# A change to a kernel

A Trainium2 kernel in Tile for eight cores. Each change is traced through the code before it is run; then its result is given, and at the end why.

## The inputs

From the reference program:

~~~python
kernel_name = 'mk_flamingo_gated_d1_seqx_r4_ab5aec'
~~~

The reference program's inputs, by name, type and shape, before any split over the cores:

~~~text
x: bfloat16 [4, 512, 512]
ctx_2048: bfloat16 [4, 1024, 512]
g_xattn: bfloat16 [1]
g_ffn: bfloat16 [1]
L0_xattn_wq: bfloat16 [512, 512]
L0_xattn_bq: bfloat16 [512]
L0_xattn_wkv: bfloat16 [1024, 512]
L0_xattn_bkv: bfloat16 [1024]
L0_xattn_wp: bfloat16 [512, 512]
L0_xattn_bp: bfloat16 [512]
L0_ffn_gate_w: bfloat16 [512, 1536]
L0_ffn_up_w: bfloat16 [512, 1536]
L0_ffn_down_w: bfloat16 [1536, 512]
L0_ffn_gate_scale: bfloat16 [1536]
L0_ffn_up_scale: bfloat16 [1536]
L0_ffn_down_scale: bfloat16 [512]
~~~

## The kernel

This version passes the check below.

~~~python
from contextlib import ExitStack
import concourse.bass as bass
from concourse import mybir
from concourse.libnrt import PhysicalAddress, get_dma_mask_from_physical
from concourse.masks import make_identity
from concourse.replica_groups import logical_to_physical_core_id
FP = mybir.dt.float32
BF = mybir.dt.bfloat16
U16 = mybir.dt.uint16
I32 = mybir.dt.int32
ACT = mybir.ActivationFunctionType
ALU = mybir.AluOpType
AX = mybir.AxisListType
PSUM = bass.MemoryType.PSUM
SUM_LO, SUM_HI = 1e-20, 1e25
MAGIC = 12582912.0
SCALE = 1.0 / (32.0 ** 0.5)
ALL8 = ("core_a", "core_b", "hbm")
BATCH = ("core_a", "core_b")
def input_shard_spec():
    return {
        "x": (BATCH, "hbm", None),
        "ctx_2048": (BATCH, "hbm", None),
        "L0_xattn_wq": ("hbm", None),
        "L0_xattn_bq": ("hbm",),
        "L0_xattn_wp": (ALL8, None),
        "L0_ffn_gate_w": (BATCH, "hbm"),
        "L0_ffn_up_w": (BATCH, "hbm"),
        "L0_ffn_down_w": (None, ALL8),
        "L0_ffn_gate_scale": ("hbm",),
        "L0_ffn_up_scale": ("hbm",),
        "L0_ffn_down_scale": (ALL8,),
    }
def _phys(arm, r):
    return logical_to_physical_core_id(arm.logical - arm.logical % 8 + r, arm.node_id_4)
def _target(arm, r):
    ph = _phys(arm, r)
    pa = PhysicalAddress.from_phys(ph, node_id=arm.node_id_4)
    return dict(
        pid=pa.pnc,
        routing_id=pa.rid,
        dma_engine_mask=get_dma_mask_from_physical(arm.pa.phys, ph),
    )
def _count(arm, src, dst):
    return bin(get_dma_mask_from_physical(_phys(arm, src), _phys(arm, dst))).count("1")
def kernel(tc, ins, outs):
    nc = tc.nc
    out = outs[0]
    V, S, G, T = nc.vector, nc.scalar, nc.gpsimd, nc.tensor
    POOL = mybir.EngineType.Pool
    with ExitStack() as st:
        sb = st.enter_context(tc.tile_pool(name="sb", bufs=1))
        wk = st.enter_context(tc.tile_pool(name="wk", bufs=2))
        pp = st.enter_context(tc.tile_pool(name="pp", bufs=4))
        ps = st.enter_context(tc.tile_pool(name="ps", bufs=1, space=PSUM))
        def s_tile():
            return ps.tile([128, 2, 512], FP, tag="s", bufs=2, name="s")
        def b_tile(dt=FP):
            return ps.tile([128, 512] if dt == FP else [128, 1024], dt, tag="b", bufs=3, name="b")
        ctx_sb = sb.tile([128, 4, 512], BF, name="ctx_sb")
        cv = ins["ctx_2048"].rearrange("a (t p) c -> p (a t) c", p=128)
        x_sb = sb.tile([128, 2, 512], BF, name="x_sb")
        xv = ins["x"].rearrange("a (t p) c -> p (a t) c", p=128)
        wq_sb = sb.tile([128, 2, 512], BF, name="wq_sb")
        wkv_sb = sb.tile([128, 4, 512], BF, name="wkv_sb", tag="wkv_sb")
        S.dma_start(out=ctx_sb[:, 0:2], in_=cv[:, 0:2])
        nc.sync.dma_start(out=x_sb[:, 0], in_=xv[:, 0])
        wqv = ins["L0_xattn_wq"].rearrange("(t p) c -> p t c", p=128)
        nc.sync.dma_start(out=wq_sb[:, 0], in_=wqv[:, 0])
        S.dma_start(out=ctx_sb[:, 2:4], in_=cv[:, 2:4])
        spid = nc.sync.partition_id()
        h256 = (spid % 2) * 256
        wkv = ins["L0_xattn_wkv"]
        bkv = ins["L0_xattn_bkv"]
        bk_sb = sb.tile([128, 2], BF, name="bk_sb")
        bq_sb = sb.tile([128, 2], BF, name="bq_sb")
        bv_b = sb.tile([128, 256], BF, name="bv_b")
        bp_b = sb.tile([128, 512], BF, name="bp_b")
        g_b = sb.tile([128, 2], BF, name="g_b")
        wp_sb = sb.tile([64, 512], BF, name="wp_sb")
        gud = sb.tile([128, 2304], BF, name="gud")
        sc_b = sb.tile([128, 1600], BF, name="sc_b")
        nc.sync.dma_start(out=wkv_sb[:, 0:2], in_=wkv[bass.ds(h256, 256), :].rearrange("(t p) c -> p t c", p=128))
        nc.sync.dma_start(out=bk_sb[:], in_=bkv[bass.ds(h256, 256)].rearrange("(t p) -> p t", p=128))
        nc.sync.dma_start(out=bq_sb[:], in_=ins["L0_xattn_bq"].rearrange("(t p) -> p t", p=128))
        nc.sync.dma_start(out=wq_sb[:, 1], in_=wqv[:, 1])
        nc.sync.dma_start(out=wkv_sb[:, 2:4], in_=wkv[bass.ds(h256 + 512, 256), :].rearrange("(t p) c -> p t c", p=128))
        nc.sync.dma_start(out=x_sb[:, 1], in_=xv[:, 1])
        nc.sync.dma_start(out=gud[:, 0:768], in_=ins["L0_ffn_gate_w"][:, :])
        nc.sync.dma_start(out=gud[:, 768:1536], in_=ins["L0_ffn_up_w"][:, :])
        nc.sync.dma_start(out=sc_b[:, 0:768], in_=ins["L0_ffn_gate_scale"][:].partition_broadcast(128))
        nc.sync.dma_start(out=sc_b[:, 768:1536], in_=ins["L0_ffn_up_scale"][:].partition_broadcast(128))
        nc.sync.dma_start(out=wp_sb[:], in_=ins["L0_xattn_wp"][:, :])
        nc.sync.dma_start(out=gud[:, 1536:2304].rearrange("p (c o) -> p c o", c=12),
                          in_=ins["L0_ffn_down_w"].rearrange("(c p) o -> p c o", p=128))
        nc.sync.dma_start(out=sc_b[:, 1536:1600], in_=ins["L0_ffn_down_scale"][:].partition_broadcast(128))
        nc.sync.dma_start(out=g_b[:, 1:2], in_=ins["g_ffn"][:].partition_broadcast(128))
        nc.sync.dma_start(out=g_b[:, 0:1], in_=ins["g_xattn"][:].partition_broadcast(128))
        nc.sync.dma_start(out=bv_b[:], in_=bkv[bass.ds(h256 + 512, 256)].partition_broadcast(128))
        nc.sync.dma_start(out=bp_b[:], in_=ins["L0_xattn_bp"][:].partition_broadcast(128))
        ms = tc.manual_schedule(engines={mybir.EngineType.PE, mybir.EngineType.Activation, mybir.EngineType.DVE, mybir.EngineType.Pool})
        ms.__enter__()
        junk = sb.tile([128, 512], BF, name="junk")
        V.memset(junk[:], 1.0)
        warm = sb.tile([128, 1], FP, name="warm")
        V.memset(warm[:], 0.0)
        S.activation(warm[:], warm[:], ACT.Tanh)
        ident = sb.tile([128, 128], BF, name="ident")
        make_identity(nc, ident[:])
        ones = sb.tile([128, 1], BF, name="ones")
        V.memset(ones[:], 1.0)
        magic = sb.tile([128, 1], FP, name="magic")
        V.memset(magic[:], MAGIC)
        mhalf = sb.tile([128, 1], FP, name="mhalf")
        V.memset(mhalf[:], -0.5)
        tg = sb.tile([128, 2], FP, name="tg")
        bkf = sb.tile([128, 2], FP, name="bkf")
        bqf = sb.tile([128, 2], FP, name="bqf")
        ctxS = sb.tile([128, 4, 512], BF, name="ctxS")
        ctxR = sb.tile([128, 4, 512], BF, name="ctxR")
        xT = [sb.tile([128, 4, 128], BF, name=f"xT{t}") for t in range(2)]
        xR = [sb.tile([128, 4, 128], BF, name=f"xR{t}") for t in range(2)]
        payp = sb.tile([128, 4, 64], BF, name="payp")
        payg = sb.tile([128, 1536], BF, name="payg")
        payd = sb.tile([128, 12, 64], BF, name="payd")
        allp = sb.tile([128, 8, 256], BF, name="allp")
        allg = sb.tile([128, 8, 1536], BF, name="allg")
        alld = sb.tile([128, 8, 768], BF, name="alld")
        oS = [sb.tile([128, 256], BF, name=f"oS{t}") for t in range(2)]
        og = [sb.tile([128, 512], BF, name=f"og{t}") for t in range(2)]
        oR = [o[:, 256:512] for o in og]
        fin = [sb.tile([128, 512], BF, name=f"fin{t}") for t in range(2)]
        land0 = sb.tile([128, 8, 512], BF, name="land0")
        land1 = [sb.tile([128, 8, 256], BF, name=f"land1{t}") for t in range(2)]
        oS2 = [sb.tile([128, 256], BF, name=f"oS2{t}") for t in range(2)]
        og2 = [sb.tile([128, 512], BF, name=f"og2{t}") for t in range(2)]
        oR2 = [o[:, 256:512] for o in og2]
        fin2 = [sb.tile([128, 512], BF, name=f"fin2{t}") for t in range(2)]
        land2 = [sb.tile([128, 8, 512], BF, name=f"land2{t}") for t in range(2)]
        bad1 = sb.tile([1, 16], FP, name="bad1")
        bad8 = sb.tile([1, 8, 16], FP, name="bad8")
        cc = st.enter_context(tc.collective(
            replica_groups=[list(range(8))],
            shared_outs=[ctxR[:], xR[0][:], xR[1][:], allp[:], allg[:], alld[:], oR[0], oR[1],
                         land0[:], land1[0][:], land1[1][:],
                         bad8[:], oR2[0], oR2[1], land2[0][:], land2[1][:]],
            sems=16,
        ))
        s_c, s_x0, s_x1, s_wp, s_wg, s_wd, s_o0, s_o1, s_f0, s_f1, s_f2, s_bad, s_p0, s_p1, s_g0, s_g1 = cc.sems
        def pair_send(dst, src, sem):
            for arm in tc.SwitchCoreId([POOL]):
                me = arm.logical % 8
                cc.remote_dma(dst, src, remote_sem=sem, **_target(arm, me ^ 1))
                cc.wait_inc(sem, _count(arm, me ^ 1, me), acquire=[dst])
        def transpose4(dst, src_blocks, copier):
            n = src_blocks[0].shape[0]
            p = b_tile(BF)
            for k in range(4):
                T.transpose(p[:, k * n:(k + 1) * n], src_blocks[k], ident[:n, :n])
            copier(dst, p[:, 0:4 * n].rearrange("p (k n) -> p k n", k=4))
        def vcopy(o, i):
            V.tensor_copy(o, i)
        def acopy(o, i):
            S.activation(o, i, ACT.Copy)
        def ctx_tile(t):
            transpose4(ctxS[:, :, t * 128:(t + 1) * 128], [ctx_sb[:, t, k * 128:(k + 1) * 128] for k in range(4)], acopy)
        def ln_stats(src, tag):
            stt = wk.tile([128, 6], FP, name=f"st{tag}", tag="bnst")
            V.bn_stats(stt[:], src)
            mv = sb.tile([128, 2], FP, name=f"mv{tag}")
            V.bn_aggr(mv[:], stt[:])
            ve = sb.tile([128, 1], FP, name=f"ve{tag}")
            V.tensor_scalar(ve[:], mv[:, 1:2], 1e-5, None, op0=ALU.add)
            rstd = sb.tile([128, 1], FP, name=f"rstd{tag}")
            G.tensor_tensor(rstd[:], ve[:], mhalf[:], op=ALU.pow)
            return mv[:, 0:1], rstd
        def quant(dst, src, scl, sx, first=None, rest=None):
            rest = rest or V
            n, w = src.shape[0], src.shape[1]
            a = wk.tile([128, 512], FP, name="qa", tag="qa")
            if first is S:
                S.activation(a[:n, :w], src, ACT.Identity, bias=magic[:n], scale=scl)
            else:
                V.tensor_scalar(a[:n, :w], src, scl, MAGIC, op0=ALU.mult, op1=ALU.add)
            b = wk.tile([128, 512], FP, name="qb", tag="qb")
            rest.tensor_scalar(b[:n, :w], a[:n, :w], MAGIC + 127.0, MAGIC - 127.0, op0=ALU.min, op1=ALU.max)
            if sx is None:
                rest.tensor_scalar(dst, b[:n, :w], MAGIC, None, op0=ALU.subtract)
            else:
                rest.tensor_scalar(dst, b[:n, :w], MAGIC, sx, op0=ALU.subtract, op1=ALU.mult)
        xst = {}
        def x_stats(t):
            mean, rstd = ln_stats(x_sb[:, t], f"x{t}")
            xc = wk.tile([128, 512], FP, name="xc", tag="xc")
            V.tensor_scalar(xc[:], x_sb[:, t], mean, None, op0=ALU.subtract)
            am = sb.tile([128, 1], FP, name=f"am{t}")
            V.tensor_reduce(am[:], xc[:], axis=AX.X, op=ALU.max, apply_absolute_value=True)
            xst[t] = rstd, xc, am
        def x_quant(t):
            rstd, xc, am = xst[t]
            sx = sb.tile([128, 1], FP, name=f"sx{t}")
            V.tensor_scalar(sx[:], am[:], rstd[:], 1.0 / 127.0, op0=ALU.mult, op1=ALU.mult)
            V.tensor_scalar(sx[:], sx[:], 1e-8, None, op0=ALU.max)
            iv = sb.tile([128, 1], FP, name=f"iv{t}")
            V.reciprocal(iv[:], sx[:])
            V.tensor_scalar(iv[:], iv[:], rstd[:], None, op0=ALU.mult)
            xd = wk.tile([128, 512], BF, name="xd", tag="xd")
            quant(xd[:], xc[:], iv[:], sx[:])
            xst[t] = xd
        def x_out(t):
            transpose4(xT[t][:], [xst[t][:, k * 128:(k + 1) * 128] for k in range(4)], vcopy)
            pair_send(xR[t][:], xT[t][:], (s_x0, s_x1)[t])
        wqT = sb.tile([128, 4, 256], BF, name="wqT")
        wqs, wqi, wqd = [], [], []
        def wq_stats(j):
            am = sb.tile([128, 1], FP, name=f"wam{j}")
            V.tensor_reduce(am[:], wq_sb[:, j], axis=AX.X, op=ALU.max, apply_absolute_value=True)
            sw = sb.tile([128, 1], FP, name=f"wqs{j}")
            V.tensor_scalar(sw[:], am[:], 1.0 / 127.0, 1e-8, op0=ALU.mult, op1=ALU.max)
            iv = sb.tile([128, 1], FP, name=f"wiv{j}")
            V.reciprocal(iv[:], sw[:])
            wqs.append(sw)
            wqi.append(iv)
        def wq_quant(j, rest):
            wd = sb.tile([128, 512], BF, name=f"wd{j}")
            quant(wd[:], wq_sb[:, j], wqi[j][:], None, S if j == 0 else V, rest)
            wqd.append(wd)
        def wq_out(j):
            transpose4(wqT[:, :, j * 128:(j + 1) * 128], [wqd[j][:, k * 128:(k + 1) * 128] for k in range(4)], vcopy)
        wkvT = sb.tile([128, 4, 512], BF, name="wkvT")
        def wkv_tile(t, copier):
            transpose4(wkvT[:, :, t * 128:(t + 1) * 128], [wkv_sb[:, t, k * 128:(k + 1) * 128] for k in range(4)], copier)
        kT = [sb.tile([128, 1024], BF, name=f"kT{j}") for j in range(2)]
        qT = [sb.tile([128, 4, 128], BF, name=f"qT{j}") for j in range(2)]
        vS = sb.tile([128, 8, 8, 33], BF, name="vS")
        G.memset(vS[:, :, :, 32:33], 1.0)
        def ctx_rhs(half, k):
            return (ctxS, ctxR)[half][:, k, :]
        def k_proj(j, half, act):
            p = b_tile()
            for k in range(4):
                T.matmul(p[:], wkvT[:, k, j * 128:(j + 1) * 128], ctx_rhs(half, k), start=(k == 0), stop=(k == 3))
            o = kT[j][:, half * 512:(half + 1) * 512]
            if act:
                S.activation(o, p[:], ACT.Identity, bias=bkf[:, j:j + 1])
            else:
                V.tensor_scalar(o, p[:], bkf[:, j:j + 1], None, op0=ALU.add)
        def q_proj(j, slot):
            src = (xT[0], xR[0], xR[1], xT[1])[slot]
            p = b_tile()
            for k in range(4):
                T.matmul(p[:, 0:128], wqT[:, k, j * 128:(j + 1) * 128], src[:, k, :], start=(k == 0), stop=(k == 3))
            V.tensor_scalar(qT[j][:, slot, :], p[:, 0:128], wqs[j][:], bqf[:, j:j + 1], op0=ALU.mult, op1=ALU.add)
        def v_proj(kp, act):
            p = b_tile()
            for i in range(2):
                half, kk = kp // 2, (kp % 2) * 2 + i
                for k in range(4):
                    T.matmul(p[:, i * 256:(i + 1) * 256], ctx_rhs(half, k)[:, kk * 128:(kk + 1) * 128], wkvT[:, k, 256:512],
                             start=(k == 0), stop=(k == 3))
            o = vS[:, 2 * kp:2 * kp + 2, :, 0:32]
            i = p[:].rearrange("p (c h d) -> p c h d", c=2, h=8)
            if act:
                S.activation(o, i, ACT.Copy)
            else:
                V.tensor_copy(o, i)
        eb = sb.tile([128, 2304], U16, name="eb")
        em = eb[:].bitcast(BF)
        def prep_exp(lo, hi):
            V.tensor_scalar(eb[:, lo:hi], gud[:, lo:hi].bitcast(U16), 0x7F80, None, op0=ALU.bitwise_and)
            V.tensor_scalar(em[:, lo:hi], em[:, lo:hi], 2.0 ** -6, 1.5 * 2.0 ** 20, op0=ALU.max, op1=ALU.mult)
        def round_e4m3(E, lo, hi):
            t1 = wk.tile([128, 768], FP, name="t1", tag="t1")
            E.tensor_tensor(t1[:], gud[:, lo:hi], em[:, lo:hi], op=ALU.add)
            t2 = wk.tile([128, 768], FP, name="t2", tag="t2")
            E.tensor_tensor(t2[:], t1[:], em[:, lo:hi], op=ALU.subtract)
            return t2
        def bcast(dst, src, sem):
            inc = cc.remote_dma_broadcast_einops(dst[:], src, remote_sem=sem, repeat="R p f -> S p R f")
            cc.wait_inc(sem, inc, acquire=[dst[:]])
        def prep_half(E, lo):
            t2 = round_e4m3(E, lo, lo + 768)
            E.tensor_tensor(payg[:, lo:lo + 768], t2[:], sc_b[:, lo:lo + 768], op=ALU.mult)
        def prep_down():
            t2 = round_e4m3(G, 1536, 2304)
            ds2 = sb.tile([128, 64], FP, name="ds2")
            V.tensor_scalar(ds2[:], sc_b[:, 1536:1600], tg[:, 1:2], 0.5, op0=ALU.mult, op1=ALU.mult)
            G.tensor_tensor(payd[:], t2[:].rearrange("p (k i) -> p k i", k=12),
                            ds2[:].unsqueeze(1).broadcast_to([128, 12, 64]), op=ALU.mult)
        def wp_quant():
            am = sb.tile([64, 1], FP, name="wpam")
            V.tensor_reduce(am[:], wp_sb[:], axis=AX.X, op=ALU.max, apply_absolute_value=True)
            sw = sb.tile([64, 1], FP, name="wps")
            V.tensor_scalar(sw[:], am[:], 1.0 / 127.0, 1e-8, op0=ALU.mult, op1=ALU.max)
            iv = sb.tile([64, 1], FP, name="wpiv")
            V.reciprocal(iv[:], sw[:])
            wd = sb.tile([64, 512], BF, name="wpd", tag="wd0")
            quant(wd[:], wp_sb[:], iv[:], sw[:])
            xst["wp"] = wd
        def wp_out():
            transpose4(payp[:], [xst["wp"][:, k * 128:(k + 1) * 128] for k in range(4)], vcopy)
            bcast(allp, payp[:].rearrange("p k n -> p (k n)"), s_wp)
        def gate_w(k, c, base):
            o = base + (c % 6) * 128
            return allg[:, 2 * k + c // 6, o:o + 128]
        def down_w(c, r0, r1):
            return alld[:, r0:r1, c * 64:(c + 1) * 64]
        tiles = [(sl, hp, half) for sl in range(4) for half in range(2) for hp in range(4)]
        s_of, p_of, o_of = {}, {}, {}
        def qk(n):
            sl, hp, half = tiles[n]
            j, r0 = hp // 2, (hp % 2) * 64
            s = s_tile()
            for kk in range(4):
                for hh in range(2):
                    r = r0 + 32 * hh
                    T.matmul(s[:, hh, kk * 128:(kk + 1) * 128],
                             kT[j][r:r + 32, half * 512 + kk * 128: half * 512 + (kk + 1) * 128],
                             qT[j][r:r + 32, sl, :], start=True, stop=True, tile_position=(r, 0))
            s_of[n] = s
        def ex(n):
            p = pp.tile([128, 2, 512], BF, name="p", tag="p")
            S.activation(p[:], s_of.pop(n)[:], ACT.Exp, scale=SCALE)
            p_of[n] = p
        def o_tile():
            return ps.tile([128, 512], FP, tag="o", bufs=1, name="o")
        def o_view(t):
            return t[:, 0:264].rearrange("p (h d) -> p h d", h=8)
        def dummy(t, cols, start=False):
            w = 512 if start else 128
            for _ in range(cols // w):
                T.matmul(t[:, 512 - w:512], junk[:, 0:128], junk[:, 0:w], start=start, stop=True, skip_group_check=True)
        def scale_rows(dst, op, rc):
            t = wk.tile([128, 256], FP, name="on", tag="on")
            V.tensor_tensor(t[:].rearrange("p (h d) -> p h d", h=8), op[:, :, 0:32],
                            rc.unsqueeze(2).broadcast_to([128, 8, 32]), op=ALU.mult)
            V.tensor_tensor(dst, t[:], bv_b[:], op=ALU.add)
        def pv(n):
            sl, hp, half = tiles[n]
            if n % 8 == 0:
                o_of[sl] = o_tile()
            op, p = o_view(o_of[sl]), p_of.pop(n)
            for hh in range(2):
                for kk in range(4):
                    hd = hp * 2 + hh
                    T.matmul(op[:, hd, :], p[:, hh, kk * 128:(kk + 1) * 128], vS[:, half * 4 + kk, hd, :],
                             start=(n % 8 == 0 and hh == 0 and kk == 0), stop=(half == 1 and kk == 3), skip_group_check=True)
        sums = sb.tile([128, 4, 8], FP, name="sums")
        def bad_send():
            ok = sb.tile([128, 32], FP, name="ok")
            fl = sums[:].rearrange("p s h -> p (s h)")
            V.tensor_scalar(ok[:], fl, SUM_LO, None, op0=ALU.is_ge)
            V.scalar_tensor_tensor(ok[:], fl, SUM_HI, ok[:], op0=ALU.is_le, op1=ALU.mult)
            okm = sb.tile([128, 1], FP, name="okm")
            V.tensor_reduce(okm[:], ok[:], axis=AX.X, op=ALU.min)
            bad = sb.tile([128, 1], BF, name="bad")
            V.tensor_scalar(bad[:], okm[:], -1.0, 1.0, op0=ALU.mult, op1=ALU.add)
            pc = o_tile()
            T.matmul(pc[0:1, 0:1], bad[:], ones[:], start=True, stop=True)
            V.memset(bad1[:], 0.0)
            V.tensor_copy(bad1[:, 0:1], pc[0:1, 0:1])
            inc = cc.remote_dma_broadcast_einops(bad8[:], bad1[:], remote_sem=s_bad, repeat="R p f -> S p R f")
            cc.wait_inc(s_bad, inc, acquire=[bad8[:]])
        def bad_sum():
            nbad = sb.tile([1, 1], I32, name="nbad")
            tot = sb.tile([1, 1], FP, name="tot")
            V.tensor_reduce(tot[:], bad8[:], axis=AX.XY, op=ALU.add)
            V.tensor_copy(nbad[:], tot[:])
            return nbad
        ocs = {}
        def norm_copy(sl):
            oc = ocs[sl] = wk.tile([128, 8, 33], FP, name="oc", tag="oc")
            V.tensor_copy(oc[:], o_view(o_of[sl]))
        def norm(sl, dst):
            oc = ocs[sl]
            rc = wk.tile([128, 8], FP, name="rc", tag="rc")
            V.reciprocal(rc[:], oc[:, :, 32])
            scale_rows(dst, oc, rc[:])
            V.tensor_copy(sums[:, sl, :], oc[:, :, 32])
        wr = {}
        mode = {"tail": False}
        def wp_rel():
            wpr = wr[0] = sb.tile([128, 4, 512], BF, name="wpr", tag="wkv_sb")
            hh = (wr["pid"] % 2) * 128
            src = allp
            for i in range(2):
                for e in range(2):
                    off = (hh + e * 64) if i == 0 else (128 - hh + e * 64)
                    G.tensor_copy(wpr[:, 2 * i + e, :].rearrange("p (r o) -> p r o", r=8), src[:, :, bass.ds(off, 64)])
        def block(t, og, dst, v=""):
            am2 = sb.tile([128, 2], FP, name=f"oam2{v or t}")
            for i in ((0, 1) if t == 0 else (1, 0)):
                V.tensor_reduce(am2[:, i:i + 1], og[:, i * 256:(i + 1) * 256], axis=AX.X, op=ALU.max, apply_absolute_value=True)
                yield 0
            so = sb.tile([128, 1], FP, name=f"so{v or t}")
            V.tensor_tensor(so[:], am2[:, 0:1], am2[:, 1:2], op=ALU.max)
            V.tensor_scalar(so[:], so[:], 1.0 / 127.0, 1e-8, op0=ALU.mult, op1=ALU.max)
            iv = sb.tile([128, 1], FP, name=f"oiv{v or t}")
            V.reciprocal(iv[:], so[:])
            yield 0
            oq = wk.tile([128, 512], BF, name="oq", tag="xd")
            quant(oq[:], og[:], iv[:], None)
            V.tensor_scalar(so[:], so[:], tg[:, 0:1], None, op0=ALU.mult)
            yield 0
            yield 0
            oT = sb.tile([128, 4, 128], BF, name=f"oT{v or t}", tag=f"oT{0 if v else t}")
            transpose4(oT[:], [oq[:, k * 128:(k + 1) * 128] for k in range(4)], vcopy)
            yield 512
            yield 0
            p = b_tile()
            for k in range(4):
                T.matmul(p[:], oT[:, k, :], wr[0][:, k, :], start=(k == 0), stop=(k == 3))
            x1 = sb.tile([128, 512], FP, name=f"x1{v or t}", tag=f"x1{0 if v else t}")
            V.scalar_tensor_tensor(x1[:], p[:], so[:], xb[t][:], op0=ALU.mult, op1=ALU.add)
            mean, rstd = ln_stats(x1[:], f"f{v or t}")
            yield 2048
            yield 0
            xn = wk.tile([128, 512], BF, name="xn", tag="xd")
            V.tensor_scalar(xn[:], x1[:], mean, rstd[:], op0=ALU.subtract, op1=ALU.mult)
            yield 0
            yield 0
            xnT = sb.tile([128, 4, 128], BF, name=f"xnT{v or t}", tag=f"xnT{0 if v else t}")
            transpose4(xnT[:], [xn[:, k * 128:(k + 1) * 128] for k in range(4)], vcopy)
            yield 512
            yield 0
            fu = sb.tile([128, 12, 128], BF, name=f"fu{v or t}", tag=f"fu{0 if v else t}")
            for g in range(3):
                if mode["tail"]:
                    s = ps.tile([128, 512], FP, tag="s", bufs=2, name="sg")
                    pw = (s[:], b_tile()[:])
                else:
                    pw = (b_tile()[:], b_tile()[:])
                for w, base in ((0, 0), (1, 768)):
                    for c4 in range(4):
                        for k in range(4):
                            T.matmul(pw[w][:, c4 * 128:(c4 + 1) * 128], gate_w(k, g * 4 + c4, base), xnT[:, k, :],
                                     start=(k == 0), stop=(k == 3))
                        if c4 == 1 and w == 1:
                            th = wk.tile([128, 512], FP, name="th", tag="qa")
                            S.activation(th[:], pw[0], ACT.Tanh, scale=0.5)
                            tt = wk.tile([128, 512], FP, name="tt", tag="qb")
                            V.scalar_tensor_tensor(tt[:], th[:], 1.0, pw[0], op0=ALU.add, op1=ALU.mult)
                        if c4 == 3 and w == 1:
                            V.tensor_tensor(fu[:, g * 4:(g + 1) * 4, :].rearrange("p c n -> p (c n)"), pw[1], tt[:], op=ALU.mult)
                        yield 512
            nh = 2 if t else 1
            ph = [b_tile() for _ in range(nh)]
            for c0, c1 in (((0, 8), (8, 12)) if t else ((0, 12),)):
                for h in range(nh):
                    cols = slice(h * 512 // nh, (h + 1) * 512 // nh)
                    for c in range(c0, c1):
                        T.matmul(ph[h][:, cols], fu[:, c, :], down_w(c, h * 8 // nh, (h + 1) * 8 // nh), start=(c == 0), stop=(c == 11))
                        if c < 11:
                            yield 512 // nh
                    if c1 == 12:
                        V.tensor_tensor(dst[:, cols], ph[h][:, cols], x1[:, cols], op=ALU.add)
                        yield 1
        def final_send(land, src, sem):
            for arm in tc.SwitchCoreId([POOL]):
                me = arm.logical % 8
                cc.remote_dma(land[:, me, :], src, remote_sem=sem, **_target(arm, 0))
                if me == 0:
                    cc.wait_inc(sem, sum(_count(arm, r, 0) for r in range(8)), acquire=[land[:]])
        def store(land, t, cols):
            with tc.If(spid == 0):
                nc.sync.dma_start(out=out.rearrange("b n c -> (b n) c").rearrange("(r q p) c -> q p r c", r=8, q=2)[t][:, :, cols],
                                  in_=land[:])
        own0, own1 = og[0][:, 0:256], og[1][:, 0:256]
        xb = []
        def run(gens, budget):
            done = 0
            while gens and done < budget:
                c = next(gens[0], None)
                if c is None:
                    gens.pop(0)
                elif c == 0:
                    break
                else:
                    done += c
            return done
        wt = o_tile()
        dummy(wt, 3072, True)
        ctx_tile(0)
        ctx_tile(1)
        x_stats(0)
        wq_stats(0)
        dummy(wt, 512, True)
        ctx_tile(2)
        ctx_tile(3)
        pair_send(ctxR[:], ctxS[:], s_c)
        x_quant(0)
        V.tensor_copy(bkf[:], bk_sb[:])
        V.tensor_copy(bqf[:], bq_sb[:])
        dummy(wt, 1024, True)
        wkv_tile(0, acopy)
        wq_quant(0, V)
        k_proj(0, 0, True)
        wkv_tile(1, acopy)
        x_out(0)
        wq_out(0)
        wkv_tile(2, acopy)
        wkv_tile(3, acopy)
        k_proj(1, 0, True)
        wq_stats(1)
        wq_quant(1, V)
        dummy(wt, 1024, True)
        q_proj(0, 0)
        wq_out(1)
        qk(0)
        qk(1)
        prep_exp(0, 768)
        prep_half(G, 0)
        def late_consts():
            for t in range(2):
                b = sb.tile([128, 512], FP, name=f"xb{t}")
                V.scalar_tensor_tensor(b[:], bp_b[:], tg[:, 0:1], x_sb[:, t], op0=ALU.mult, op1=ALU.add)
                xb.append(b)
        def first(n):
            if n == 0:
                v_proj(0, False)
                prep_exp(768, 1536)
                x_stats(1)
                prep_half(G, 768)
            elif n == 1:
                k_proj(1, 1, True)
                v_proj(1, False)
                x_quant(1)
            elif n == 2:
                S.activation(tg[:], g_b[:], ACT.Tanh)
                v_proj(2, False)
            elif n == 3:
                v_proj(3, False)
                x_out(1)
                bcast(allg, payg[:], s_wg)
            elif n == 4:
                q_proj(0, 1)
                q_proj(1, 1)
                prep_exp(1536, 2304)
                return 1024
            elif n == 5:
                wp_quant()
                prep_down()
            elif n == 8:
                wp_out()
                wr["pid"] = G.partition_id()
                bcast(alld, payd[:].rearrange("p k i -> p (k i)"), s_wd)
                late_consts()
                return 256
            elif n in (11, 12):
                for j in range(2):
                    q_proj(j, n - 9)
                return 1024
            return 0 if n > 4 else 2048
        gens = []
        blk1 = block(1, og[1], fin[1])
        for n in range(34):
            if n < 32:
                ex(n)
            if n == 0:
                k_proj(0, 1, True)
                q_proj(1, 0)
            if n + 2 < 32:
                qk(n + 2)
            m = n - 2
            done = first(n)
            if m >= 0:
                pv(m)
                if m == 16:
                    gens.append(block(0, og[0], fin[0]))
                done += run(gens, 1024 - done)
                dummy(o_of[tiles[m][0]], (1024 if m % 8 == 7 else 768 if m > 25 else 512) - done)
                if m % 8 == 7:
                    norm_copy(m // 8)
                if m == 7:
                    norm(0, own0)
                if m == 15:
                    norm(1, oS[0][:])
                    pair_send(oR[0], oS[0][:], s_o0)
                    wp_rel()
                if m == 25:
                    norm(2, oS[1][:])
                    pair_send(oR[1], oS[1][:], s_o1)
                if m == 29:
                    next(blk1)
        norm(3, own1)
        mode["tail"] = True
        wt = o_tile()
        run(gens, 2560)
        budgets = [2560, 2048, 2048, 1024, 1024, 2560, 2048, 1024, 1024]
        sent = 0
        while True:
            c = next(blk1, None)
            if c is None:
                break
            if c == 0 and budgets:
                want = budgets.pop(0)
                got = run(gens, want)
                if got < want and not gens:
                    dummy(wt, want - got, True)
            if not gens and not sent:
                sent = 1
                final_send(land0, fin[0][:], s_f0)
            if c == 512 and not budgets and sent == 1:
                sent = 2
                bad_send()
            if c == 1:
                if sent == 2:
                    final_send(land1[0], fin[1][:, 0:256], s_f1)
                else:
                    final_send(land1[1], fin[1][:, 256:512], s_f2)
                sent += 1
        nbad = bad_sum()
        store(land0, 0, slice(0, 512))
        store(land1[0], 1, slice(0, 256))
        store(land1[1], 1, slice(256, 512))
        ms.__exit__(None, None, None)
        def exact(sl, dst):
            op = o_view(o_tile())
            for hd in range(8):
                j, r = hd // 4, (hd % 4) * 32
                s = s_tile()
                for half in range(2):
                    T.matmul(s[:, half, :], qT[j][r:r + 32, sl, :], kT[j][r:r + 32, half * 512:(half + 1) * 512],
                             start=True, stop=True, tile_position=(r, 0))
                mx = wk.tile([128, 1], FP, name="mx", tag="mx")
                V.tensor_reduce(mx[:], s[:], axis=AX.XY, op=ALU.max)
                V.tensor_scalar(mx[:], mx[:], -SCALE, None, op0=ALU.mult)
                p = pp.tile([128, 2, 512], BF, name="p", tag="p")
                S.activation(p[:], s[:], ACT.Exp, bias=mx[:], scale=SCALE)
                tp = b_tile(BF)
                for kc in range(8):
                    T.transpose(tp[:, kc * 128:(kc + 1) * 128], p[:, kc // 4, (kc % 4) * 128:(kc % 4 + 1) * 128], ident[:])
                pT = pp.tile([128, 8, 128], BF, name="pT", tag="p")
                V.tensor_copy(pT[:].rearrange("p k q -> p (k q)"), tp[:])
                for kc in range(8):
                    T.matmul(op[:, hd, :], pT[:, kc, :], vS[:, kc, hd, :], start=(kc == 0 and hd == 0), stop=(kc == 7),
                             skip_group_check=True)
            rc = wk.tile([128, 8], FP, name="rc", tag="rc")
            V.reciprocal(rc[:], op[:, :, 32])
            scale_rows(dst, op, rc[:])
        flag = nc.values_load(nbad[0:1, 0:1], min_val=0, max_val=1024)
        with tc.If(flag > 0):
            exact(1, oS2[0][:])
            pair_send(oR2[0], oS2[0][:], s_p0)
            exact(2, oS2[1][:])
            pair_send(oR2[1], oS2[1][:], s_p1)
            exact(0, og2[0][:, 0:256])
            exact(3, og2[1][:, 0:256])
            for t, sem in ((0, s_g0), (1, s_g1)):
                for _ in block(t, og2[t], fin2[t], "x"):
                    pass
                final_send(land2[t], fin2[t][:], sem)
                store(land2[t], t, slice(0, 512))
~~~

## The check

Each version is built for the chip and then run in the instruction-level simulator with its race detector on. The run must end, and the outputs must be finite and agree with the reference within bounds. A version can fail by a data race, a semaphore race, a deadlock, NaN or inf, wrong values, a read of memory that it has not written, or a refusal by the build. The simulator fills memory that was never written with NaN and refuses most reads of bytes that still belong to an earlier tile. Tile gives a tile its slot at its first write; tiles of one tag take their slots in the order in which the code first writes them, while other ready work may be reordered; a deadlock over slots is found when the kernel is built.

## Change 1, to the kernel above

~~~diff
--- before.py
+++ after.py
@@ -305,7 +305,7 @@
             return allg[:, 2 * k + c // 6, o:o + 128]
         def down_w(c, r0, r1):
             return alld[:, r0:r1, c * 64:(c + 1) * 64]
-        tiles = [(sl, hp, half) for sl in range(4) for half in range(2) for hp in range(4)]
+        tiles = [(sl, hp, half) for sl in range(4) for j in range(2) for half in range(2) for hp in (2 * j, 2 * j + 1)]
         s_of, p_of, o_of = {}, {}, {}
         def qk(n):
             sl, hp, half = tiles[n]
@@ -346,7 +346,7 @@
                     T.matmul(op[:, hd, :], p[:, hh, kk * 128:(kk + 1) * 128], vS[:, half * 4 + kk, hd, :],
                              start=(n % 8 == 0 and hh == 0 and kk == 0), stop=(half == 1 and kk == 3), skip_group_check=True)
         sums = sb.tile([128, 4, 8], FP, name="sums")
-        def bad_send():
+        def bad_rows():
             ok = sb.tile([128, 32], FP, name="ok")
             fl = sums[:].rearrange("p s h -> p (s h)")
             V.tensor_scalar(ok[:], fl, SUM_LO, None, op0=ALU.is_ge)
@@ -355,6 +355,8 @@
             V.tensor_reduce(okm[:], ok[:], axis=AX.X, op=ALU.min)
             bad = sb.tile([128, 1], BF, name="bad")
             V.tensor_scalar(bad[:], okm[:], -1.0, 1.0, op0=ALU.mult, op1=ALU.add)
+            return bad
+        def bad_send(bad):
             pc = o_tile()
             T.matmul(pc[0:1, 0:1], bad[:], ones[:], start=True, stop=True)
             V.memset(bad1[:], 0.0)
@@ -435,12 +437,23 @@
                         for k in range(4):
                             T.matmul(pw[w][:, c4 * 128:(c4 + 1) * 128], gate_w(k, g * 4 + c4, base), xnT[:, k, :],
                                      start=(k == 0), stop=(k == 3))
-                        if c4 == 1 and w == 1:
+                        if c4 == 1 and w == 1 and mode["tail"] and t == 0:
+                            th = wk.tile([128, 512], FP, name="th", tag="qa")
+                            S.activation(th[:], pw[0], ACT.Tanh, scale=0.5)
+                            gs = wk.tile([128, 512], FP, name="gs", tag="t1")
+                            S.activation(gs[:], pw[0], ACT.Copy)
+                            tt = wk.tile([128, 512], FP, name="tt", tag="t2")
+                            G.scalar_tensor_tensor(tt[:], th[:], 1.0, gs[:], op0=ALU.add, op1=ALU.mult)
+                        elif c4 == 1 and w == 1:
                             th = wk.tile([128, 512], FP, name="th", tag="qa")
                             S.activation(th[:], pw[0], ACT.Tanh, scale=0.5)
                             tt = wk.tile([128, 512], FP, name="tt", tag="qb")
                             V.scalar_tensor_tensor(tt[:], th[:], 1.0, pw[0], op0=ALU.add, op1=ALU.mult)
-                        if c4 == 3 and w == 1:
+                        if c4 == 3 and w == 1 and mode["tail"] and t == 0:
+                            us = wk.tile([128, 512], FP, name="us", tag="xc")
+                            S.activation(us[:], pw[1], ACT.Copy)
+                            G.tensor_tensor(fu[:, g * 4:(g + 1) * 4, :].rearrange("p c n -> p (c n)"), us[:], tt[:], op=ALU.mult)
+                        elif c4 == 3 and w == 1:
                             V.tensor_tensor(fu[:, g * 4:(g + 1) * 4, :].rearrange("p c n -> p (c n)"), pw[1], tt[:], op=ALU.mult)
                         yield 512
             nh = 2 if t else 1
@@ -495,21 +508,17 @@
         wkv_tile(0, acopy)
         wq_quant(0, V)
         k_proj(0, 0, True)
-        wkv_tile(1, acopy)
         x_out(0)
         wq_out(0)
         wkv_tile(2, acopy)
         wkv_tile(3, acopy)
-        k_proj(1, 0, True)
+        dummy(wt, 512, True)
+        q_proj(0, 0)
         wq_stats(1)
-        wq_quant(1, V)
-        dummy(wt, 1024, True)
-        q_proj(0, 0)
-        wq_out(1)
+        dummy(wt, 512, True)
         qk(0)
         qk(1)
-        prep_exp(0, 768)
-        prep_half(G, 0)
+        wq_quant(1, V)
         def late_consts():
             for t in range(2):
                 b = sb.tile([128, 512], FP, name=f"xb{t}")
@@ -517,24 +526,30 @@
                 xb.append(b)
         def first(n):
             if n == 0:
-                v_proj(0, False)
+                v_proj(0, True)
+                wkv_tile(1, vcopy)
+            elif n == 1:
+                wq_out(1)
+                k_proj(1, 0, False)
+                q_proj(1, 0)
+                prep_exp(0, 768)
+                prep_half(G, 0)
+                v_proj(1, True)
+            elif n == 2:
+                v_proj(2, False)
                 prep_exp(768, 1536)
                 x_stats(1)
                 prep_half(G, 768)
-            elif n == 1:
+            elif n == 3:
                 k_proj(1, 1, True)
-                v_proj(1, False)
+                v_proj(3, False)
+                S.activation(tg[:], g_b[:], ACT.Tanh)
                 x_quant(1)
-            elif n == 2:
-                S.activation(tg[:], g_b[:], ACT.Tanh)
-                v_proj(2, False)
-            elif n == 3:
-                v_proj(3, False)
-                x_out(1)
-                bcast(allg, payg[:], s_wg)
             elif n == 4:
                 q_proj(0, 1)
                 q_proj(1, 1)
+                x_out(1)
+                bcast(allg, payg[:], s_wg)
                 prep_exp(1536, 2304)
                 return 1024
             elif n == 5:
@@ -558,7 +573,6 @@
                 ex(n)
             if n == 0:
                 k_proj(0, 1, True)
-                q_proj(1, 0)
             if n + 2 < 32:
                 qk(n + 2)
             m = n - 2
@@ -587,7 +601,7 @@
         wt = o_tile()
         run(gens, 2560)
         budgets = [2560, 2048, 2048, 1024, 1024, 2560, 2048, 1024, 1024]
-        sent = 0
+        sent, bad = 0, None
         while True:
             c = next(blk1, None)
             if c is None:
@@ -600,9 +614,11 @@
             if not gens and not sent:
                 sent = 1
                 final_send(land0, fin[0][:], s_f0)
-            if c == 512 and not budgets and sent == 1:
+            if len(budgets) == 3 and bad is None:
+                bad = bad_rows()
+            if not budgets and sent == 1:
                 sent = 2
-                bad_send()
+                bad_send(bad)
             if c == 1:
                 if sent == 2:
                     final_send(land1[0], fin[1][:, 0:256], s_f1)
~~~

### Trace

1. Hunks, in order.
 - `tiles`: head-pair group j now outside `half`; alters which `kT`, `qT`, `vS` parts each n needs.
 - `bad_send` split: `bad_rows` does the DVE part on `sums`; `bad_send(bad)` does PSUM tag `o`, `bad1`, `s_bad`.
 - `block`: for t == 0 in the tail, ACT copies `pw[0]` to `gs` (tag t1) and `pw[1]` to `us` (tag xc); Pool computes `tt` (tag t2) and `fu`.
 - Prologue: `wkv_tile(1)`, `k_proj(1,0)`, `wq_out(1)` and `prep_exp`/`prep_half` leave; `q_proj(0,0)` moves up; `wq_quant(1)` follows `qk(1)`.
 - `first`: work redistributed over n = 0..4.
 - Main loop: `q_proj(1,0)` leaves n = 0.
 - Tail: `bad_rows` at three budgets left; `bad_send` no longer waits for c == 512.

2. Tile order by hand, sl = 0: n=0 (hp0, half0), 1 (hp1, half0), 2 (hp0, half1), 3 (hp1, half1), 4 (hp2, half0), 5 (hp3, half0), 6 (hp2, half1), 7 (hp3, half1). `hp // 2` gives kT[0] for n 0..3 and kT[1] for 4..7. All (hp, half) pairs appear once per slot, so every head still gets eight accumulating matmuls.

3. Is each `qk` operand written first? `qk(0)` and `qk(1)` read kT[0] columns 0:512 and qT[0] slot 0: `k_proj(0, 0, True)` and `q_proj(0, 0)` precede them. `q_proj(0,0)` reads wqT 0:128 from `wq_out(0)`, `wqs[0]`, `bqf` and xT[0] from `x_out(0)`, all earlier. `qk(2)` at n=0 and `qk(3)` at n=1 read kT[0] 512:1024; `k_proj(0, 1, True)` stands before `qk(2)`.

4. `qk(4)` at n=2 reads kT[1] low half and qT[1] slot 0. `first(1)` ran at n=1: `wq_out(1)`, `k_proj(1, 0, False)`, `q_proj(1, 0)`. These need wkvT columns 128:256, written by `wkv_tile(1, vcopy)` in `first(0)`, and `wqd[1]`, appended by `wq_quant(1, V)` before the loop. `qk(6)` at n=4 is issued before `first(4)` and reads kT[1] high half; `k_proj(1, 1, True)` is in `first(3)`. `qk(8)` at n=6 wants slot 1 of qT[0]; slot 1 of both qT is made in `first(4)`. `qk(16)` and `qk(24)` come at n=14 and 22, after n=11 and 12. Every producer precedes its reader.

5. Values for `pv`. `pv(0)` at n=2 reads vS chunks 0..3: `v_proj(0)` at n=0 and `v_proj(1)` at n=1. `pv(2)` at n=4 is now the first half1 reader, earlier than before, and needs chunks 4..7: `v_proj(2)` in `first(2)` and `v_proj(3)` in `first(3)`. All four use wkvT 256:512, from `wkv_tile(2)` and `(3)` in the prologue. The earlier need is met by one trip.

6. PSUM accumulation in the `o` bank. Only n % 8 == 0 with hh = kk = 0 carries start. The Trainium skill's PSUM page says that such a matmul clears the bits of the whole bank and that later ones overwrite where the bit is clear and add where set. Heads 4..7 are first written at n=4 and 5, with bits still clear on their columns; the dummies touch only columns 384:512, clear of 0:264. Half1 then adds. `norm_copy` stays at m % 8 == 7, after both halves of all heads, so the sums are complete.

7. Moved constants. `tg` is now written at n=3; readers are `prep_down` (n=5), `late_consts` (n=8) and later blocks. `x_stats(1)` at n=2 precedes `x_quant(1)` at n=3 and `x_out(1)` at n=4. slot 2 and 3 projections run at n=11 and 12. `payg` halves are both produced before `bcast(allg, ...)` at n=4; gate reads begin after m=16. `prep_exp(0, 768)` stands before `prep_half(G, 0)`. Tag wd0: `wp_quant` at n=5 follows `wq_out(0)`. Tag wkv_sb: `wp_rel` at m=15 follows the last `wkv_tile`.

8. Can the Pool queue lock up across cores? Order per core: ctx send and wait, x0 send and wait, prep_half, the second statistic's `pow`, prep_half, x1 send and wait, then the `s_wg` broadcast and wait. Each send precedes its own wait and all cores share the order. A peer's send needs only work earlier in its own order. Each semaphore still has its single use on this path, so no increment can satisfy another wait.

9. Tail Pool branch. Does Pool touch PSUM? `gs` and `us` are SBUF copies by `S.activation(..., ACT.Copy)`; `th`, `tt` and `fu` are SBUF as well, satisfying the rule that GpSimd has no PSUM access. The arithmetic is still (tanh + 1) * gate * up in fp32 with a bf16 output. `mode["tail"]` may flip between c4 == 1 and c4 == 3, but `tt` is bound by either branch before `fu`.

10. Slots there: t1 and t2 have two slots of 768 fp32, larger than the 512 needed; xc two of 512. Their earlier tiles have their last reads in `prep_down` (n=5) and `x_quant(1)` (n=3). Between `tt` and its read only block 1 steps interleave, and those use none of t1, t2, xc. No tag or bank is added. `pw` banks are released after the ACT copies, which stand before the next allocation in program order.

11. Operand legality: `G.scalar_tensor_tensor(tt[:], th[:], 1.0, gs[:], ...)` is the only new kind of Pool instruction. Operands are fp32 SBUF, 128 by 512, from partition 0, with ordinary add and mult. The Trainium skill does not say whether Pool takes this form; no printed line refuses it. This stays an open risk. `G.tensor_tensor` with a bf16 output already occurs for `payg`.

12. Tail control. After `next(blk1)` at m=29, block 1 has nine zero yields left: 1 for the second maximum, 1 after `iv`, 2 after quant, 1 after the first 512, 1 after 2048, 2 after `xn`, 1 after the second 512. Nine budgets match. Six pops leave three, so `bad_rows()` runs once, after `norm(3, own1)` has filled `sums`. Generator yields and `first` return values are unchanged, so block 0 drains as it did, by the last `run`.

13. `bad_send(bad)` runs in the iteration of the ninth pop. Within it, any `dummy(wt, ...)` comes first, then `pc = o_tile()`. With budgets empty, `wt` is never written again, so `o`'s single slot is free. `sent` becomes 2 well before the first c == 1, so `land1[0]` and `land1[1]` still go to `s_f1` and `s_f2`. `bad` is not None because `bad_rows` ran three pops earlier.

14. The fallback `block(..., "x")` also takes the Pool branch for t == 0, since `mode["tail"]` remains True; `gs`, `us`, `tt` are allocated there afresh, and outside the manual schedule Tile supplies the waits.

15. Weighing: dependencies, slots, banks and semaphores all close. The riskiest new access is the earlier half1 read in `pv(2)`, closed by `v_proj(3, False)` in `first(3)`; the riskiest instruction is the Pool `scalar_tensor_tensor`, whose refusal would be a build failure. A pass is expected.

Verdict before the run: it passes the check (chance of passing: 73 in 100).

### Result

The version was refused by the build.

~~~text
ValueError: I-6512: Engine Pool is invalid for TensorScalarPtr instruction. Must be DVE. A scalar_tensor_tensor runs only on the Vector engine (DVE), and the compiler refuses the program. Use nc.vector.scalar_tensor_tensor
~~~

## Trying a fix

Step 11 left this open: I-6512 rejects Engine Pool for TensorScalarPtr, here `G.scalar_tensor_tensor(tt[:], th[:], 1.0, gs[:], ...)`, the code's only Pool scalar_tensor_tensor. The repair must keep (th + 1) * gs on Pool, so two `G.tensor_tensor` calls, a form already used, compute th * gs and then add gs.

~~~diff
--- before.py
+++ after.py
@@ -444,5 +444,6 @@
                             S.activation(gs[:], pw[0], ACT.Copy)
                             tt = wk.tile([128, 512], FP, name="tt", tag="t2")
-                            G.scalar_tensor_tensor(tt[:], th[:], 1.0, gs[:], op0=ALU.add, op1=ALU.mult)
+                            G.tensor_tensor(tt[:], th[:], gs[:], op=ALU.mult)
+                            G.tensor_tensor(tt[:], tt[:], gs[:], op=ALU.add)
                         elif c4 == 1 and w == 1:
                             th = wk.tile([128, 512], FP, name="th", tag="qa")
~~~

Both new instructions are fp32 SBUF `tensor_tensor` calls with mult and add, forms that Pool already runs in `round_e4m3` and `prep_half`. th * gs + gs equals (th + 1) * gs up to fp32 rounding. The second call updates `tt` in place on the same partitions, and no tile or slot is added. The remaining risk is a fault elsewhere in the reordered prologue or tail that the refusal hid. Chance of passing: 83 in 100.

The patched version passed the check.

The pass confirms that the build takes both `G.tensor_tensor` calls and that the outputs stay within bounds; the patched version was not run on a chip. It cures the fault and gives up only the single fused instruction, with one more Pool pass and a slightly different fp32 rounding. "must keep (th + 1) * gs on Pool" is too strong: the product can stay there while `S` or `V` forms th + 1.

## Why change 1 failed

The build message itself gives the rule that decides the case: a `scalar_tensor_tensor` belongs to the Vector engine, whatever its dtypes, shapes and memory. In the kernel before the change, the same expression in `block` ran as `V.scalar_tensor_tensor`, and every other use of the form was on `V` too, which is what protected these lines.

On a chip. The build refuses this version, so no program exists and nothing reaches a chip.

The trace in hindsight. Step 11 found the right line and let it pass. It rested on "no printed line refuses it", with dtype, shape and partition checked instead of engine. The printed code gave a hint: every other `scalar_tensor_tensor` is on `V`, while Pool's arithmetic in `round_e4m3`, `prep_half` and `prep_down` is all `tensor_tensor`. That is a hint, not proof; the build message gives the rule. Step 15 named that instruction as the riskiest one and its refusal as a build failure, yet forecast a pass. The rest of the weighing held: the patched version passed with the reordered prologue and tail as they were.

Step 8 treats each `pair_send` and `bcast` as a wait in the Pool queue. `cc.wait_inc` by default executes nothing there; later uses of the acquired buffers wait for the count. Its conclusion does not depend on that error.

To carry over. When a change moves an operation from `nc.vector` to `nc.gpsimd`, check that this instruction form is allowed on Pool, apart from operand memory and dtype; `scalar_tensor_tensor` is Vector only.
